# A change to a kernel

A Trainium2 kernel in raw Bass. Each change is traced through the code before it is run; then its result is given, and at the end why.

## The kernel

This version passes the check below. Parts that the changes do not touch are left out, as marked.

~~~python
from contextlib import ExitStack
import concourse.bass as bass
from concourse import mybir
F32 = mybir.dt.float32
I32 = mybir.dt.int32
BF16 = mybir.dt.bfloat16
ALU = mybir.AluOpType
ACT = mybir.ActivationFunctionType
AX = mybir.AxisListType
P = 128
# ... lines 11 to 16 stand in the diff
DECIDED = 1e-28
PASSES_MAX = 4096
FAR = 1e30
NOWHERE = 1 << 15
MSG_TO_ACC = 2
BATCH = 3
TINY = 1e-30
RMAX = bass.bass_isa.ReduceOp.max
PAD_DST = 1 << 20
AHEAD = 5
BANKED = 4
ZR = 12
SOON = AHEAD + 1
def pipeline(eng, count, unroll, head, stages, tail=0, rounds=None):
    last = max(lag for _, lag in stages)
    head = -(-head // unroll) * unroll
    counted = rounds is None
    if counted:
        rounds = (count - head - tail) // unroll
    def peeled(i):
        for stage, lag in stages:
            if 0 <= i - lag and (not counted or i - lag < count):
                stage(i - lag, (i - lag) % unroll, (i - lag) // unroll)
    for i in range(head):
        peeled(i)
    with eng.Fori(0, rounds) as r:
# ... lines 43 to 61 left out
            v = i - lag
            if 0 <= v < count:
                stage(v, v % unroll, v // unroll)
def early(item, depth):
    return isinstance(item, int) and item < depth
def gnn_moe_kernel(nc, E, x, x_turned, src_cols, dst_cols, dst_flat, dst_last, W, a_src, a_dst, gate_w, gate_b, w1, b1, w2, b2, gamma, beta, out):
    N, D = out.shape
    HEADS, DH = a_src.shape
    EXPERTS, _, F = w1.shape
    TOP = 2
    NT = -(-N // P)
    REST = N - (NT - 1) * P
    KD = D // P
    FC = F // P
    ROW = D + HEADS
    CHUNKS = -(-E // P)
    GROUPS = -(-CHUNKS // G)
    assert GROUPS * G * P > E
    TILE_SPAN = 1 << (NT - 1).bit_length()
    assert GROUPS * RING * TILE_SPAN < 1 << 24
    FULL = E // (G * P)
    VISITS = FULL + NT
    BLOCKS = -(-CHUNKS // P)
    FULL_CHUNKS = E // P
    DR, HEAD = 4, 12
    MOST = (N * TOP + EXPERTS * (P - 1)) // P
    TILES = HEAD + -(-(MOST - HEAD) // DR) * DR
    assert N * TOP // P > HEAD
    z_table = nc.dram_tensor("z_table", [NT * P, ROW], F32).ap()
    dst_rows = nc.dram_tensor("dst_rows", [BLOCKS * P * P], BF16).ap()
    norm_rows = nc.dram_tensor("norm_rows", [NT * P, D], F32).ap()
    pair_rows = nc.dram_tensor("pair_rows", [(TOP * NT + TILES) * P, D], F32).ap()
    whole = ExitStack()
    def sem(name):
        return nc.alloc_semaphore(name=name)
    def sb(ctx, name, shape, dt=F32):
        return ctx.enter_context(nc.sbuf_tensor(name, shape, dt))
    def ps(ctx, name, shape=(P, 512)):
        return ctx.enter_context(nc.psum_tensor(name, list(shape), F32))
    def over(ap, shape):
        return ap.to_broadcast(shape)
    with whole:
        xs = sb(whole, "xs", [P, NT, D])
        ident = sb(whole, "ident", [P, P])
        affine = sb(whole, "affine", [P, 2 * D])
        eps_col = sb(whole, "eps_col", [P, 1])
        share = sb(whole, "share", [P, TOP, NT])
        slot_ends = sb(whole, "slot_ends", [P, TILES, 2], I32)
        tile_expert = sb(whole, "tile_expert", [1, TILES], I32)
        b1T = sb(whole, "b1T", [P, EXPERTS, FC])
        tile_rounds = sb(whole, "tile_rounds", [1, 1], I32)
        attention = whole.enter_context(ExitStack())
        ones = sb(attention, "ones", [P, P])
        iota_p = sb(attention, "iota_p", [P, 1])
        iota_f = sb(attention, "iota_f", [P, 512])
        gate_row = sb(attention, "gate_row", [P, EXPERTS])
        mean = sb(attention, "mean", [P, NT])
        rstd = sb(attention, "rstd", [P, NT])
        ln_tmp = sb(attention, "ln_tmp", [P, 2, NT])
# ... lines 121 to 129 left out
        src_idx = sb(graph, "src_idx", [P, BLOCKS * P], I32)
        dst_col = sb(graph, "dst_col", [P, BLOCKS * P])
        visit_base = sb(graph, "visit_base", [P, VISITS])
        visit_tile = sb(graph, "visit_tile", [1, VISITS], I32)
        visit_group = sb(graph, "visit_group", [1, VISITS], I32)
        visit_word = sb(graph, "visit_word", [1, VISITS], I32)
        group_free = sb(graph, "group_free", [1, GROUPS + 1], I32)
# ... lines 137 to 150 left out
                count[0] += 1
                instruction.then_inc(semaphore, 1)
                eng.wait_ge(semaphore, base + count[0])
            return step
        apart = sem("apart")
        before_a = nc.snapshot_sems()
        a_const = sem("a_const"); a_filled = sem("a_filled"); a_masks = sem("a_masks"); a_identz = sem("a_identz")
        XC = 4
        PART = (NT - 1) // XC
        assert PART % 4 == 0
        a_x = [sem(f"a_x{i}") for i in range(XC + 1)]
        PIECE = 4
        a_piece = [a_x[0]] + [sem(f"a_piece{i}") for i in range(1, PART // PIECE)]
        a_edges = [sem(f"a_edges{i}") for i in range(3)]; a_w = sem("a_w"); a_rows = sem("a_rows"); a_late = sem("a_late"); a_last = sem("a_last")
        a_vstep = sem("a_vstep"); a_bulk = sem("a_bulk"); a_arrived = sem("a_arrived")
        a_es = sem("a_es")
        a_wprod = sem("a_wprod"); a_sums = sem("a_sums"); a_centred = sem("a_centred")
        a_xT = [sem(f"a_xT{i}") for i in range(-(-NT // PIECE))]; a_turned = sem("a_turned"); a_inverse = sem("a_inverse")
        a_last_f = sem("a_last_f"); a_last_ps = sem("a_last_ps"); a_ge = sem("a_ge"); a_cnt = sem("a_cnt")
        a_stats = sem("a_stats"); a_var = sem("a_var"); a_root = sem("a_root"); a_waug = sem("a_waug")
        a_z_ps = sem("a_z_ps")
        a_spread = sem("a_spread"); a_all = sem("a_all"); a_passes = sem("a_passes")
        a_mod = sem("a_mod"); a_mod_saved = sem("a_mod_saved")
        a_z = sem("a_z"); a_store = [sem(f"a_store{i}") for i in range(ZR)]
        with ExitStack() as ctx:
            stats = sb(ctx, "stats_a", [P, NT, 6])
            dst_raw = sb(ctx, "dst_raw", [P, BLOCKS * P], I32)
            dst_i = sb(ctx, "dst_i", [P, BLOCKS * P], I32)
            dst_mod = sb(ctx, "dst_mod", [P, BLOCKS * P], I32)
            dst_mod_h = sb(ctx, "dst_mod_h", [P, BLOCKS * P], BF16)
            wcat = sb(ctx, "wcat", [P, KD, D + 2 * HEADS])
            centred = sb(ctx, "centred", [P, KD, D + 2 * HEADS])
            wprod = sb(ctx, "wprod", [P, 2, KD, D])
            last_i = sb(ctx, "last_i", [1, FULL], I32)
            last_f = sb(ctx, "last_f", [1, FULL])
            iota_i = sb(ctx, "iota_i", [P, 512], I32)
            iota_pi = sb(ctx, "iota_pi", [P, 1], I32)
            below = sb(ctx, "below", [P, 3, 512])
            thr = sb(ctx, "thr", [P, 4])
            rows_bc = sb(ctx, "rows_bc", [P, 2 * D])
            visit_slot = sb(ctx, "visit_slot", [1, VISITS], I32)
            spread = sb(ctx, "spread", [P, 2, 3 * HEADS])
            spread_all = sb(ctx, "spread_all", [P, 2, 2 * HEADS])
            npass_f = sb(ctx, "npass_f", [P, 2])
            z_out = sb(ctx, "z_out", [P, ZR, D + 2 * HEADS])
            psA = [ps(ctx, f"psA{i}") for i in range(3)]
            psZ = [ps(ctx, f"psZa{i}") for i in range(4)]
            psW = ps(ctx, "psWa")
            block = ctx.enter_context(nc.Block())
            TABLES = 1
            EARLY = NT - PART - 4
            @block.sync
            def _(sp):
                sp.dma_start(wcat[:, :, 0:D], W).then_inc(a_w, 16)
                def load_rows(part):
                    at = slice(part * PART, min((part + 1) * PART, NT))
                    if part:
                        sp.dma_start(xs[:, at, :], x[:, at, :]).then_inc(a_x[part], 16)
                    else:
# ... lines 210 to 216 left out
                for part in range(2):
                    load_rows(part)
                    for i in range(PIECES):
                        load_turned(part * PIECES + i)
                behind = {0: (2, ()), 2: (None, (6,)), 4: (None, (7,)), 6: (None, (8,)), 8: (3, ()), 10: (4, (9,)),
                          12: (None, (10,)), 14: (None, (11, 12))}
                for to, r in ((gate_row[:, :], gate_b), (affine[:, 0:D], gamma), (affine[:, D:2 * D], beta)):
                    sp.dma_start(to, over(r.unsqueeze(0), [P, to.shape[-1]])).then_inc(a_late, 16)
                sp.dma_start(gate[:, :, :], gate_w.rearrange("(c p) e -> p c e", p=P)).then_inc(a_late, 16)
                for t in range(NT):
                    sp.wait_ge(a_z, t + 1)
                    sp.dma_start(z_table[t * P:(t + 1) * P, :], z_out[:, t % ZR, 0:ROW]).then_inc(a_store[t % ZR], 16)
                    if t in behind:
                        part, pieces = behind[t]
                        if part is not None:
                            load_rows(part)
# ... lines 233 to 241 left out
                sp.dma_start(dst_rows.rearrange("(p f) -> p f", p=P), dst_mod_h[:, :]).then_inc(a_mod_saved, 16)
# ... lines 243 to 247 left out
            def _(act):
                for i, r in enumerate((a_src, a_dst)):
                    act.dma_start(rows_bc[:, i * D:(i + 1) * D], over(r.rearrange("h d -> (h d)").unsqueeze(0), [P, D])).then_inc(a_rows, 16)
                if True:
                    act.dma_start(last_i[:, :], dst_last.unsqueeze(0)).then_inc(a_last, 16)
                def zero_sums(t, s, r):
                    at = bass.ds(t, 1)
                    nc.scalar.activation(acc[:, at, :].rearrange("p o c -> p (o c)"), over(ones[:, 0:1], [P, ROW]), ACT.Copy, scale=0.0)
                act.wait_ge(a_const, 5)
                def root(part, at):
                    act.wait_ge(a_var, part + 1)
                    nc.scalar.activation(rstd[:, at], ln_tmp[:, 0, at], ACT.Sqrt, bias=eps_col[:, 0:1]).then_inc(a_root, 1)
                root(0, slice(0, PART))
                def next_root(t, s, r):
                    if s == 8 and not (isinstance(r, int) and r >= XC):
                        part = r + 1
                        root(part, slice(XC * PART, NT) if isinstance(r, int) and r == XC - 1 else bass.ds(part * PART, PART))
                def copy_z(t, s, r):
# ... lines 266 to 272 left out
                    nc.scalar.activation(z_out[:, s % ZR, :], psZ[s % 4][:, 0:D + 2 * HEADS], ACT.Copy,
                                         scale=rstd[:, bass.ds(t, 1)]).then_inc(a_z, 1)
                pipeline(act, NT, PART, PART, [(next_root, 0), (copy_z, 0), (zero_sums, 0)], tail=PART + 1)
            @block.gpsimd
            def _(pool):
# ... lines 278 to 295 left out
                def arrive(part):
                    pool.wait_ge(a_x[part], 16)
# ... lines 298 to 320 left out
            def _(dve):
# ... lines 322 to 327 left out
                for k in range(2):
                    nc.vector.tensor_tensor(wprod[:, k, :, :], wcat[:, :, 0:D], over(rows_bc[:, k * D:(k + 1) * D].unsqueeze(1), [P, KD, D]),
# ... lines 330 to 338 left out
                def tile_stats(t, s, r):
                    nc.vector.bn_stats(stats[:, bass.ds(t, 1), :].rearrange("p o s -> p (o s)"),
                                       xs[:, bass.ds(t, 1), :].rearrange("p o c -> p (o c)")).then_inc(a_stats, 1)
                def invert(part, at, part_step):
                    dve.wait_ge(a_root, part + 1)
# ... lines 344 to 356 left out
                def next_part(t, s, r):
# ... lines 358 to 361 left out
                    at = slice(XC * PART, NT) if n == 1 else bass.ds((r + 1) * PART, PART)
# ... lines 363 to 373 left out
                def copy_es(t, s, r):
                    dve.wait_ge(a_z, t + 1)
                    nc.vector.tensor_copy(esed[:, bass.ds(t, 1), :].rearrange("p o c -> p (o c)"),
# ... lines 377 to 383 left out
                def aside(t, s, r):
# ... lines 385 to 393 left out
                    if t == TABLES + 3:
# ... lines 395 to 398 left out
                        nc.vector.tensor_scalar(below[:, 0, 0:VISITS], iota_f[:, 0:VISITS], thr[:, 2:3], None, ALU.is_ge).then_inc(a_ge, 1)
                        nc.vector.tensor_scalar(below[:, 1, 0:GROUPS], iota_f[:, 0:GROUPS], thr[:, 1:2], None, ALU.is_gt).then_inc(a_ge, 1)
                    if t == TABLES + 6:
                        dve.wait_ge(a_cnt, 2)
                        step(nc.vector.tensor_scalar(visit_base[:, :], psA[1][:, 0:VISITS], -float(P), None, ALU.mult))
                        step(nc.vector.tensor_copy(visit_tile[:, :], psA[1][0:1, 0:VISITS]))
                        step(nc.vector.scalar_tensor_tensor(out=visit_group[:, :], in0=psA[1][0:1, 0:VISITS], scalar=-1.0,
                                                            in1=iota_f[0:1, 0:VISITS], op0=ALU.mult, op1=ALU.add))
                        step(nc.vector.tensor_scalar(visit_slot[:, :], visit_group[:, :], RING - 1, None, ALU.bitwise_and))
                        step(nc.vector.tensor_copy(visit_word[:, :], visit_slot[:, :]))
                        step(nc.vector.scalar_tensor_tensor(out=visit_word[:, MSG_TO_ACC:VISITS], in0=visit_tile[:, 0:VISITS - MSG_TO_ACC],
                                                            scalar=float(RING), in1=visit_slot[:, MSG_TO_ACC:VISITS], op0=ALU.mult, op1=ALU.add))
                        step(nc.vector.scalar_tensor_tensor(out=visit_word[:, 0:VISITS - SOON], in0=visit_group[:, SOON:VISITS],
                                                            scalar=float(RING * TILE_SPAN), in1=visit_word[:, 0:VISITS - SOON], op0=ALU.mult, op1=ALU.add))
                        step(nc.vector.memset(group_free[:, 0:RING], 0))
                        step(nc.vector.tensor_tensor(group_free[:, RING - 1:GROUPS + 1], psA[2][0:1, 0:GROUPS - RING + 2],
                                                     iota_f[0:1, 0:GROUPS - RING + 2], ALU.add))
                    if t == EARLY + 5:
                        dve.wait_ge(a_edges[0], 16)
                        step(nc.vector.tensor_scalar(dst_mod[:, :], dst_raw[:, :], P - 1, None, ALU.bitwise_and))
                        nc.vector.tensor_copy(dst_mod_h[:, :], dst_mod[:, :]).then_inc(a_mod, 1)
# ... lines 420 to 432 left out
            def _(pe):
# ... lines 434 to 438 left out
                def aside(t, s, r):
                    if not isinstance(t, int):
                        return
                    if t == TABLES + 1:
                        pe.wait_ge(a_last_f, 1)
                        nc.tensor.matmul(psA[0][:, 0:FULL], ones[0:1, :], last_f[0:1, :], start=True, stop=True).then_inc(a_last_ps, 1)
                    if t == TABLES + 4:
                        pe.wait_ge(a_ge, 2)
                        nc.tensor.matmul(psA[1][:, 0:VISITS], ones[0:NT, :], below[0:NT, 0, 0:VISITS], start=True, stop=True).then_inc(a_cnt, 1)
                        nc.tensor.matmul(psA[2][:, 0:GROUPS], ones[0:NT, :], below[0:NT, 1, 0:GROUPS], start=True, stop=True).then_inc(a_cnt, 1)
                def project(t, s, r):
                    if early(t, 1):
                        pe.wait_ge(a_centred, KD)
                    if s == 0:
                        pe.wait_ge(a_turned, r + 1)
                    if not early(t, 4):
                        pe.wait_ge(a_z, t - 3)
                    for c in range(KD):
                        last = nc.tensor.matmul(psZ[s % 4][:, 0:D + 2 * HEADS], acc[:, t, c * P:(c + 1) * P],
                                                centred[:, c, :], start=c == 0, stop=c == KD - 1)
                    last.then_inc(a_z_ps, 1)
                for t in range(NT):
                    aside(t, t % PIECE, t // PIECE)
                    project(t, t % PIECE, t // PIECE)
        nc.clear_and_free_semaphores(nc.allocated_since(before_a))
        nc.all_engine_barrier()
        b_vstep = sem("b_vstep")
        b_landed = [sem(f"b_landed{i}") for i in range(RING)]
# ... lines 467 to 474 stand in the diff
        b_fstep = sem("b_fstep"); b_rden = sem("b_rden"); b_scaled = sem("b_scaled"); b_added = sem("b_added")
        b_stats = sem("b_stats"); b_var = sem("b_var")
        b_root = sem("b_root"); b_ready = sem("b_ready"); b_xn = sem("b_xn"); b_xT_ps = sem("b_xT_ps"); b_xT = sem("b_xT")
        b_log_ps = sem("b_log_ps"); b_log = sem("b_log"); b_saved = [sem(f"b_saved{i}") for i in range(4)]
        BATCHES = [range(t, t + BATCH) for t in range(0, NT - NT % BATCH - BATCH, BATCH)]
        BATCHES.append(range(BATCHES[-1].stop, NT))
        NB = len(BATCHES)
        SPANS = [(n, n + 1) for n in range(0, NB - 2, 2)] + [(n,) for n in range(NB - 2, NB)]
        SUMMED = AHEAD + 2 + MSG_TO_ACC
        CLOSES = [FULL + tiles.stop - 1 + SUMMED for tiles in BATCHES]
        WEIGHED = {CLOSES[n] + 3 + max(min(i, 2), 1) - 1: [] for n in range(NB) for i in range(BATCH)}
        for n in range(NB - 1):
            for i, t in enumerate(BATCHES[n]):
                WEIGHED[CLOSES[n] + 3 + max(i, 1) - 1].append(t)
        NORMED = {}
        for p, batches in enumerate(SPANS):
            for t in range(BATCHES[batches[0]].start, BATCHES[batches[-1]].stop):
                NORMED[max([CLOSES[batches[-1]] + 8] + [at + 1 for at in NORMED])] = (t, p)
        FINISH = max(NORMED) + 6
        XN = 4
        SH = 2 * HEADS
        PER_PASS = (b_pstep, b_nodes, b_group, *b_dst, b_rows, b_S, b_ST, b_dest, b_estep, b_arg, b_p, b_msg, b_sum, b_acc, b_es, b_fstep, b_rden,
                    b_scaled, b_added, b_stats, b_var, b_root, b_ready, b_xn, b_xT_ps, b_xT, b_log_ps, b_log, *b_saved)
        assert sorted(one.num for one in PER_PASS) == list(range(b_pstep.num, b_saved[-1].num + 1))
        PASS_STEPS = 8
        FIN_STEPS = 2 * NB + (BULK + 1) * len(SPANS)
        SR = 8
        MR = 4
        with ExitStack() as ctx:
            nodes = sb(ctx, "nodes", [P, NT, SH])
            decided = sb(ctx, "decided", [P, NT, HEADS])
            pass_tmp = sb(ctx, "pass_tmp", [P, NT, HEADS])
            passes_left = sb(ctx, "passes_left", [P, 32])
            rden_b = pass_tmp
            ring = sb(ctx, "ring", [P, RING, G, ROW])
            es_edge = sb(ctx, "es_edge", [P, 4, G, HEADS])
            S = sb(ctx, "S", [P, MR, G, P])
            ST = sb(ctx, "ST", [P, MR, G * P])
            dst_bc = sb(ctx, "dst_bc", [P, ROWS, G * P], BF16)
            earg = sb(ctx, "earg", [P, 4, 3, G * HEADS])
            msg = sb(ctx, "msg", [P, MR, G, ROW])
            psE = [ps(ctx, f"psEb{i}") for i in range(SR // BANKED)]
            psM = [ps(ctx, f"psMb{i}") for i in range(2)]
            psP = [ps(ctx, f"psPb{i}") for i in range(2)]
            psT = ps(ctx, "psTb")
            psL = ps(ctx, "psLb")
            stats = sb(ctx, "stats_b", [P, NT, 6])
            shift = sb(ctx, "shift_b", [P, NT])
            xn = sb(ctx, "xnb", [P, XN, D])
            xnT = sb(ctx, "xnTb", [P, XN, D])
            def dest_of(s):
                return psE[s // BANKED][:, (s % BANKED) * G * SH:(s % BANKED + 1) * G * SH]
            block = ctx.enter_context(nc.Block())
            @block.sync
            def _(sp):
                npass = sp.value_load(npass_i[0:1, 0:1], min_val=1, max_val=PASSES_MAX)
                with sp.Fori(0, npass) as k:
                    def uses(s):
                        return len(range(s, GROUPS, RING))
# ... lines 534 to 563 stand in the diff
                                        *((b_saved[i], 16 * len(range(i, NT, XN))) for i in range(XN)), (b_pstep, PASS_STEPS), (b_nodes, 1)):
                        sp.wait_ge(done, total)
                    sp.wait_ge(b_over, 4 * k + 4)
                    sp.sem_inc(apart, 1)
                    sp.sem_clear(range(b_pstep.num, b_saved[-1].num + 1))
                    sp.sem_inc(b_go, 1)
            @block.gpsimd
            def _(pool):
                npass = pool.value_load(npass_i[0:1, 0:1], min_val=1, max_val=PASSES_MAX)
                with pool.Fori(0, npass) as k:
                    def gather(g, s, r):
                        done = pool.value_load(group_free[0:1, bass.ds(g, 1)], min_val=0, max_val=VISITS)
                        pool.wait_ge(b_msg, done + 1)
                        pool.sem_inc(apart, 1)
                        for c in range(G):
                            at = src_idx[:, g * G + c:g * G + c + 1]
                            nc.gpsimd.indirect_dma_start(ring[:, s, c, :], None, z_table,
                                                         bass.IndirectOffsetOnAxis(ap=at, axis=0)).then_inc(b_landed[s], 16)
                    for g in range(GROUPS):
                        gather(g, g % RING, g // RING)
                    pool.drain()
                    pool.sem_inc(b_over, 1)
                    pool.wait_ge(b_go, k + 1)
            @block.vector
            def _(dve):
                step = stepper(dve, b_vstep)
                step(nc.vector.tensor_copy(nodes[:, :, 0:HEADS], esed[:, :, HEADS:SH]))
                step(nc.vector.tensor_copy(passes_left[:, 0:1], npass_i[:, :]))
                npass = dve.value_load(npass_i[0:1, 0:1], min_val=1, max_val=PASSES_MAX)
                with dve.Fori(0, npass) as k:
                    dve.sem_inc(b_msg, 1)
                    made = [0]
                    def pass_step(instruction):
                        made[0] += 1
                        instruction.then_inc(b_pstep, 1)
                        dve.wait_ge(b_pstep, made[0])
                    den = acc[:, :, D:ROW]
                    pass_step(nc.vector.tensor_scalar(decided[:, :, :], den, DECIDED, None, ALU.is_ge))
                    pass_step(nc.vector.tensor_tensor(pass_tmp[:, :, :], esed[:, :, HEADS:SH],
                                                      over(level[:, :].unsqueeze(1), [P, NT, HEADS]), ALU.add))
                    pass_step(nc.vector.scalar_tensor_tensor(out=pass_tmp[:, :, :], in0=pass_tmp[:, :, :], scalar=SLOPE,
                                                             in1=pass_tmp[:, :, :], op0=ALU.mult, op1=ALU.max))
                    pass_step(nc.vector.scalar_tensor_tensor(out=nodes[:, :, HEADS:SH], in0=decided[:, :, :], scalar=FAR,
                                                             in1=pass_tmp[:, :, :], op0=ALU.mult, op1=ALU.add))
                    pass_step(nc.vector.tensor_scalar(level[:, :], level[:, :], LEVEL, None, ALU.subtract))
                    pass_step(nc.vector.tensor_scalar(passes_left[:, 0:1], passes_left[:, 0:1], 1.0, None, ALU.subtract))
                    pass_step(nc.vector.tensor_scalar(passes_left[:, 1:2], passes_left[:, 0:1], 0.0, None, ALU.is_equal))
                    pass_step(nc.vector.tensor_scalar(passes_left[:, 2:3], passes_left[:, 1:2], -1.0, 1.0, ALU.mult, ALU.add))
                    for h in range(HEADS):
                        nc.vector.tensor_tensor(acc[:, :, h * DH:(h + 1) * DH], acc[:, :, h * DH:(h + 1) * DH],
                                                       over(decided[:, :, h:h + 1], [P, NT, DH]), ALU.mult)
                    assert made[0] == PASS_STEPS
                    nc.vector.tensor_tensor(den, den, decided[:, :, :], ALU.mult).then_inc(b_nodes, 1)
                    dve.wait_ge(b_nodes, 1)
                    dve.sem_inc(apart, 1)
                    def make_ST(v, s, r):
                        if early(v, SOON):
                            group = dve.value_load(visit_group[0:1, v:v + 1], min_val=0, max_val=GROUPS - 1)
# ... lines 622 to 628 stand in the diff
                    def one_hot(v, s, r):
                        dve.wait_ge(b_p, v + 1)
                        if not early(v, MR):
                            dve.wait_ge(b_sum, v - MR + 1)
                        nc.vector.tensor_tensor(S[:, s % MR, :, :], over(iota_f[:, 0:P].unsqueeze(1), [P, G, P]),
                                                over(psP[s % 2][:, G * HEADS:G * HEADS + G].unsqueeze(2), [P, G, P]), ALU.is_equal).then_inc(b_S, 1)
                    def e_add(v, s, r):
                        dve.wait_ge(b_es, v + 1)
                        dve.wait_ge(b_dest, min(v + BANKED - s % BANKED, VISITS))
                        dest = dest_of(s).rearrange("p (g c) -> p g c", g=G)
                        nc.vector.tensor_tensor(earg[:, s % 4, 0, :].rearrange("p (g h) -> p g h", g=G),
                                                es_edge[:, s % 4, :, :], dest[:, :, 0:HEADS], ALU.add).then_inc(b_estep, 1)
                    def e_lrelu(v, s, r):
                        dve.wait_ge(b_estep, 3 * v + 1)
                        nc.vector.scalar_tensor_tensor(out=earg[:, s % 4, 1, :], in0=earg[:, s % 4, 0, :], scalar=SLOPE,
                                                       in1=earg[:, s % 4, 0, :], op0=ALU.mult, op1=ALU.max).then_inc(b_estep, 1)
                    def e_shift(v, s, r):
                        dve.wait_ge(b_estep, 3 * v + 2)
                        dest = dest_of(s).rearrange("p (g c) -> p g c", g=G)
                        nc.vector.tensor_tensor(earg[:, s % 4, 2, :].rearrange("p (g h) -> p g h", g=G),
                                                earg[:, s % 4, 1, :].rearrange("p (g h) -> p g h", g=G),
                                                dest[:, :, HEADS:SH], ALU.subtract).then_inc(b_estep, 1)
                    def e_clamp(v, s, r):
                        dve.wait_ge(b_estep, 3 * v + 3)
                        nc.vector.tensor_scalar(earg[:, s % 4, 0, :], earg[:, s % 4, 2, :], 0.0, None, ALU.min).then_inc(b_arg, 1)
                    settled = [0]
# ... lines 655 to 658 left out
                    def finish(i):
                        for n, tiles in enumerate(BATCHES):
                            at = slice(tiles.start, tiles.stop)
                            if i == CLOSES[n]:
# ... lines 663 to 667 left out
                                if n == NB - 1:
                                    dve.wait_ge(b_rden, NB)
                                    for t in tiles:
                                        sums = acc[:, t, 0:D].rearrange("p (h d) -> p h d", h=HEADS)
                                        nc.vector.tensor_tensor(sums, sums, over(rden_b[:, t, :].unsqueeze(2), [P, HEADS, DH]), ALU.mult).then_inc(b_scaled, 1)
# ... lines 673 to 696 left out
                    def look_up(v, s, r):
                        word[0] = dve.value_load(visit_word[0:1, v:v + 1], min_val=0, max_val=GROUPS * RING * TILE_SPAN - 1)
                    def message(v, s, r):
                        slot = word[0] & (RING - 1)
                        dve.wait_ge(b_p, v + 1)
                        nc.vector.tensor_tensor(msg[:, s % MR, :, 0:D].rearrange("p g (h d) -> p g h d", h=HEADS),
                                                ring[:, bass.ds(slot, 1), :, 0:D].rearrange("p o g (h d) -> p (o g) h d", h=HEADS),
                                                over(psP[s % 2][:, 0:G * HEADS].rearrange("p (g h) -> p g h", g=G).unsqueeze(3),
                                                     [P, G, HEADS, DH]), ALU.mult).then_inc(b_msg, 1)
                    def accumulate(v, s, r):
                        if isinstance(v, int) and v + MSG_TO_ACC >= VISITS:
                            tile = dve.value_load(visit_tile[0:1, v:v + 1], min_val=0, max_val=NT - 1)
                        else:
                            tile = ((word[0] >> (RING.bit_length() - 1)) & (TILE_SPAN - 1)).with_bounds(min_val=0, max_val=NT - 1)
# ... lines 711 to 713 left out
                        at = acc[:, bass.ds(tile, 1), :].rearrange("p o c -> p (o c)")
                        nc.vector.tensor_tensor(at, at, psM[s % 2][:, 0:ROW], ALU.add).then_inc(b_acc, 1)
                    written_out(VISITS, SR, [(look_up, AHEAD + 1), (e_add, AHEAD), (make_ST, 0), (e_lrelu, AHEAD),
                                                       (accumulate, AHEAD + 1 + MSG_TO_ACC), (e_shift, AHEAD), (one_hot, AHEAD + 1),
                                                       (e_clamp, AHEAD), (message, AHEAD + 1), (finish, None)], steps=FINISH)
                    dve.wait_ge(b_acc, VISITS)
# ... lines 720 to 723 left out
            def _(act):
                npass = act.value_load(npass_i[0:1, 0:1], min_val=1, max_val=PASSES_MAX)
                with act.Fori(0, npass) as k:
                    held = []
                    def locate(v, s, r):
                        group = held.pop(0)
                        if not early(v, 2):
                            act.wait_ge(b_msg, v)
                        nc.scalar.activation(psP[s % 2][:, G * HEADS:G * HEADS + G], dst_col[:, bass.ds(group * G, G)], ACT.Identity,
                                             bias=visit_base[:, v:v + 1])
                    def open_group(v, s, r):
                        group = act.value_load(visit_group[0:1, v:v + 1], min_val=0, max_val=GROUPS - 1)
                        held.append(group)
                        slot = group & (RING - 1)
                        act.wait_ge(b_group, group + 1)
                        if not early(v, 4):
                            act.wait_ge(b_arg, v - 3)
                        nc.scalar.copy(es_edge[:, s % 4, :, :],
                                       ring[:, bass.ds(slot, 1), :, D:ROW].rearrange("p o g h -> p (o g) h")).then_inc(b_es, 1)
                    def exponent(v, s, r):
# ... lines 744 to 746 left out
                        nc.scalar.activation(msg[:, s % MR, :, D:ROW], earg[:, s % 4, 0, :].rearrange("p (g h) -> p g h", g=G),
                                             ACT.Exp)
                        nc.scalar.activation(psP[s % 2][:, 0:G * HEADS], earg[:, s % 4, 0, :], ACT.Exp).then_inc(b_p, 1)
# ... lines 750 to 780 left out
                    written_out(VISITS, SR, [(open_group, AHEAD + 2), (locate, AHEAD + 3), (exponent, AHEAD + 3), (finish, None)], steps=FINISH)
# ... lines 782 to 784 left out
            def _(pe):
                npass = pe.value_load(npass_i[0:1, 0:1], min_val=1, max_val=PASSES_MAX)
                with pe.Fori(0, npass) as k:
                    pe.wait_ge(b_nodes, 1)
                    pe.sem_inc(apart, 1)
                    def destination(v, s, r):
                        tile = pe.value_load(visit_tile[0:1, v:v + 1], min_val=0, max_val=NT - 1)
                        pe.wait_ge(b_ST, v + 1)
                        if s % BANKED == 0 and not early(v, SR):
                            pe.wait_ge(b_arg, v - SR + BANKED)
                        for c in range(G):
                            last = nc.tensor.matmul(dest_of(s)[:, c * SH:(c + 1) * SH], ST[:, s % MR, c * P:(c + 1) * P],
                                                    nodes[:, bass.ds(tile, 1), :].rearrange("p o c -> p (o c)"),
                                                    start=True, stop=True)
                        last.then_inc(b_dest, 1)
                    def weigh(v, s, r):
                        pe.wait_ge(b_msg, v + 2)
                        pe.wait_ge(b_S, v + 1)
                        if not early(v, 2):
                            pe.wait_ge(b_acc, v - 1)
                        for c in range(G):
                            last = nc.tensor.matmul(psM[s % 2][:, 0:ROW], S[:, s % MR, c, :], msg[:, s % MR, c, :],
                                                    start=c == 0, stop=c == G - 1)
# ... lines 808 to 826 left out
                    written_out(VISITS, SR, [(destination, 0), (weigh, AHEAD + 1), (finish, None)], steps=FINISH)
# ... lines 828 to 836 left out
        with ExitStack() as ctx:
# ... lines 838 to 843 left out
            total = sb(ctx, "total", [P, EXPERTS, NT])
# ... lines 845 to 873 left out
            def _(pool):
                for n, (k, lo, hi) in enumerate(LISTS):
# ... lines 876 to 878 left out
                    nc.gpsimd.tensor_tensor(high[:, n % LR, 0:hi - lo, 0, :], high[:, n % LR, 0:hi - lo, 2, :],
                                            over(tile_h[:, lo:hi].unsqueeze(2), [P, hi - lo, TILES]), ALU.mult).then_inc(c_by_tile, 1)
# ... lines 881 to 891 left out
            def _(pe):
# ... lines 893 to 901 left out
                for n, (k, lo, hi) in enumerate(LISTS):
# ... lines 903 to 905 left out
                    def place(t):
                        return nc.tensor.matmul(psL[k][:, 0:2 * TILES], low[:, n % LR, bass.ds(t, 1), :].rearrange("p o f -> p (o f)"),
                                                high[:, n % LR, bass.ds(t, 1), 0:2, :].rearrange("p o a j -> p (o a j)"),
# ... lines 909 to 919 left out
            def _(dve):
# ... lines 921 to 924 left out
                rev = over(reverse[:, :].unsqueeze(1), [P, NT, EXPERTS])
                wide = [P, NT, EXPERTS]
                for k in range(TOP):
                    step(nc.vector.tensor_reduce(top[:, k, :], logits[:, :, :], AX.X, ALU.max))
                    step(nc.vector.tensor_tensor(work[:, :, :], logits[:, :, :], over(top[:, k, :].unsqueeze(2), wide), ALU.is_equal))
                    step(nc.vector.tensor_tensor(work[:, :, :], work[:, :, :], rev, ALU.mult))
                    step(nc.vector.tensor_reduce(best[:, :], work[:, :, :], AX.X, ALU.max))
                    step(nc.vector.tensor_tensor(hot[:, k, :, :], rev, over(best[:, :].unsqueeze(2), wide), ALU.is_equal))
# ... lines 933 to 937 left out
                nc.vector.tensor_tensor(taken[:, :, :], taken[:, :, :], over(valid[:, :].unsqueeze(2), wide), ALU.mult).then_inc(c_taken, 1)
# ... lines 939 to 945 left out
                for i, (lo, hi) in enumerate(((0, HALF), (HALF, NT))):
                    step(nc.vector.tensor_copy(total[:, :, lo:hi],
                                               psN[i][:, 0:(hi - lo) * EXPERTS].rearrange("p (t e) -> p e t", e=EXPERTS)))
                flat = "p e t -> p (e t)"
                step(nc.vector.tensor_tensor_scan(upto[:, :, :].rearrange(flat), resets[:, :, :].rearrange(flat),
                                                  total[:, :, :].rearrange(flat), 0.0, ALU.mult, ALU.add))
                step(nc.vector.tensor_tensor(total[:, :, :], upto[:, :, :], total[:, :, :], ALU.subtract))
                shift = P.bit_length() - 1
# ... lines 954 to 958 left out
                step(nc.vector.tensor_scalar(tile_rounds[:, :], tile_rounds[:, :], DR.bit_length() - 1, None, ALU.arith_shift_right))
                step(nc.vector.tensor_tensor(tiles_f[:, 2, :], tiles_f[:, 1, :], tiles_f[:, 0, :], ALU.subtract))
                step(nc.vector.tensor_scalar(tiles_f[:, 3, :], tiles_f[:, 2, :], float(P), None, ALU.mult))
                step(nc.vector.tensor_tensor(total[:, :, :], total[:, :, :], over(tiles_f[:, 3, :].unsqueeze(2), [P, EXPERTS, NT]), ALU.add))
                for i, (lo, hi) in enumerate(((0, HALF), (HALF, NT))):
                    step(nc.vector.tensor_tensor(work[:, lo:hi, :], total[:, :, lo:hi].rearrange("p e t -> p t e"),
# ... lines 965 to 977 left out
                for n, (k, lo, hi) in enumerate(LISTS):
# ... lines 979 to 983 left out
                    nc.vector.tensor_tensor(high[:, n % LR, 0:hi - lo, 2, :], over(iota_h[:, 0:TILES].unsqueeze(1), tall),
                                            over(slot_ps[:, k, 1, lo:hi].unsqueeze(2), tall), ALU.is_equal).then_inc(c_eq, 1)
                    nc.vector.tensor_tensor(low[:, n % LR, 0:hi - lo, :], over(iota_h[:, :].unsqueeze(1), flat),
                                            over(slot_ps[:, k, 0, lo:hi].unsqueeze(2), flat), ALU.is_equal).then_inc(c_low, 1)
# ... lines 988 to 1008 left out
        def load_rounds(eng):
            return eng.value_load(tile_rounds[0:1, 0:1], min_val=1, max_val=(TILES - HEAD) // DR)
# ... lines 1011 to 1016 left out
        with ExitStack() as ctx:
# ... lines 1018 to 1040 left out
            def _(pool):
                def fetch(j, s, r):
# ... lines 1043 to 1046 left out
                    nc.gpsimd.indirect_dma_start(rows_sb[:, s, :], None, norm_rows,
                                                 bass.IndirectOffsetOnAxis(ap=src_sb[:, s, :], axis=0)).then_inc(d_rows[s], 16)
                def put(j, s, r):
# ... lines 1050 to 1052 left out
                    nc.gpsimd.indirect_dma_start(pair_rows, bass.IndirectOffsetOnAxis(ap=dst_sb[:, s, :], axis=0),
# ... lines 1054 to 1060 left out
            def _(pe):
# ... lines 1062 to 1078 left out
                def down(j, s, r):
                    e = pe.value_load(tile_expert[0:1, bass.ds(j, 1)], min_val=0, max_val=EXPERTS - 1)
# ... lines 1081 to 1083 left out
                    for f in range(FC):
                        w2_f = w_all[:, bass.ds(e, 1), KD * F + f * D:KD * F + (f + 1) * D].rearrange("p o f -> p (o f)")
# ... lines 1086 to 1089 left out
            def _(act):
                def copy_w1(j, s, r):
                    e = act.value_load(tile_expert[0:1, bass.ds(j, 1)], min_val=0, max_val=EXPERTS - 1)
# ... lines 1093 to 1095 left out
                    nc.scalar.copy(w1_sb[:, s % 2, :, :].rearrange("p c f -> p (c f)"),
                                   w_all[:, bass.ds(e, 1), 0:KD * F].rearrange("p o f -> p (o f)")).then_inc(d_w1, 1)
                    if not early(j, DR):
                        act.wait_ge(d_y, j - DR + 1)
                    act.dma_start(b2_sb[:, s, :], over(b2[bass.ds(e, 1), :], [P, D])).then_inc(d_b2[s], 16)
                def relu(j, s, r):
                    e = act.value_load(tile_expert[0:1, bass.ds(j, 1)], min_val=0, max_val=EXPERTS - 1)
# ... lines 1103 to 1105 left out
                    for f in range(FC):
                        last = nc.scalar.activation(hid[:, s % 2, f, :], psH[s % 2][:, f * P:(f + 1) * P], ACT.Relu,
                                                    bias=b1T[:, bass.ds(e, 1), f:f + 1].rearrange("p o f -> p (o f)"))
# ... lines 1109 to 1111 left out
            def _(dve):
                def copy_src(j, s, r):
                    if not early(j, DR):
                        dve.wait_ge(d_rows[s], 16 * r)
                    nc.vector.tensor_copy(src_sb[:, s, :], slot_ends[:, bass.ds(j, 1), 0]).then_inc(d_src, 1)
                def copy_dst(j, s, r):
                    if not early(j, DR):
                        dve.wait_ge(d_stored[s], 16 * r)
                    nc.vector.tensor_copy(dst_sb[:, s, :], slot_ends[:, bass.ds(j, 1), 1]).then_inc(d_dst, 1)
# ... lines 1121 to 1133 left out
                def add_beta(j, s, r):
                    if isinstance(j, int):
                        lo, hi = NT * j // HEAD, NT * (j + 1) // HEAD
                        nc.vector.tensor_tensor(xs[:, lo:hi, :], xs[:, lo:hi, :],
                                                over(affine[:, D:2 * D].unsqueeze(1), [P, hi - lo, D]), ALU.add)
# ... lines 1139 to 1144 left out
        with ExitStack() as ctx:
# ... lines 1146 to 1151 left out
            def _(act):
# ... lines 1153 to 1155 left out
                def spread_shares(t, s, r):
                    if not early(t, DG):
                        act.wait_ge(e_ps, t - DG + 1)
                    nc.scalar.activation(diag[:, s % DG, 0, :], ident[:, :], ACT.Copy, scale=share[:, 0, bass.ds(t, 1)]).then_inc(e_diag, 1)
# ... lines 1160 to 1198 left out
            def _(pool):
                def spread_second(t, s, r):
                    if not early(t, DG):
                        pool.wait_ge(e_ps, t - DG + 1)
                    nc.gpsimd.tensor_tensor(diag[:, s % DG, 1, :], ident[:, :], over(share[:, 1, bass.ds(t, 1)], [P, P]), ALU.mult).then_inc(e_diag2, 1)
                def finish(t, s, r):
                    pool.wait_ge(e_unit, t + 1)
                    nc.gpsimd.tensor_tensor(y[:, s, :], y[:, s, :], xs[:, bass.ds(t, 1), :].rearrange("p o c -> p (o c)"), ALU.add).then_inc(e_y, 1)
# ... lines 1207 to 1209 left out
            def _(sp):
                def load(t, s, r):
# ... lines 1212 to 1216 left out
                    else:
                        sp.dma_start(got[:, s, 0:TOP, :], pairs[bass.ds(t * P, P), :, :]).then_inc(e_got[s], 16)
                def store(t, s, r):
# ... lines 1220 to 1223 left out
                    else:
                        sp.dma_start(out[bass.ds(t * P, P), :], y[:, s, :]).then_inc(e_out[s], 16)
# ... lines 1226 to 1232 left out
def kernel(**inputs):
# ... lines 1234 to 1247 left out
    laid = {
# ... lines 1249 to 1253 left out
        "dst_last": ends["dst"][:edges // (G * P) * G * P].reshape(-1, G * P)[:, -1],
# ... lines 1255 to 1260 left out
    for name, a in laid.items():
        a = _np.ascontiguousarray(a)
        arrays[f"in_{name}_dram"] = a
        args.append(nc.dram_tensor(f"in_{name}_dram", a.shape, _mybir.dt.from_np(a.dtype), kind="ExternalInput").ap())
    out = nc.dram_tensor("out_0_dram", inputs["x"].shape, _mybir.dt.float32, kind="ExternalOutput").ap()
# ... lines 1266 to 1268 left out
~~~

## The check

Each version is built for the chip and then run in the instruction-level simulator with its race detector on. The run must end, and the outputs must be finite and agree with the reference within bounds. A version can fail by a data race, a semaphore race, a deadlock, NaN or inf, wrong values, a read of memory that it has not written, or a refusal by the build. The simulator fills memory that was never written with NaN and refuses most reads of bytes that still belong to an earlier tile.

## Change 1, to the kernel above

~~~diff
--- before.py
+++ after.py
@@ -11,6 +11,7 @@
 G = 4
 RING = 4
 ROWS = 8
+LOADED = 4
 SLOPE = 0.01
 EPS = 1e-5
 LEVEL = 64.0
@@ -467,8 +468,9 @@
         b_over = sem("b_over"); b_go = sem("b_go")
         b_pstep = sem("b_pstep"); b_nodes = sem("b_nodes")
         b_group = sem("b_group")
-        PAIRED, PAIRS = ROWS // 2, -(-GROUPS // 2)
-        b_dst = [sem(f"b_dst{i}") for i in range(PAIRED)]; b_rows = sem("b_rows")
+        PARTED, PARTS = ROWS // LOADED, -(-GROUPS // LOADED)
+        assert PARTS * LOADED * G <= BLOCKS * P
+        b_dst = [sem(f"b_dst{i}") for i in range(PARTED)]; b_rows = sem("b_rows")
         b_S = sem("b_S"); b_ST = sem("b_ST")
         b_dest = sem("b_dest"); b_estep = sem("b_estep"); b_arg = sem("b_arg"); b_p = sem("b_p")
         b_msg = sem("b_msg"); b_sum = sem("b_sum"); b_acc = sem("b_acc"); b_es = sem("b_es")
@@ -534,30 +536,30 @@
                     def relay(g, s, r):
                         sp.wait_ge(b_landed[s], 16 * G * (k * uses(s) + r + 1))
                         sp.nop().then_inc(b_group, 1)
-                    def load_pair(g, at):
-                        sp.dma_start(dst_bc[:, 2 * at:2 * at + 2, :].rearrange("p o f -> p (o f)"),
-                                     over(dst_rows[bass.ds(g * (G * P), 2 * G * P)].unsqueeze(0), [P, 2 * G * P])).then_inc(b_dst[at], 16)
-                    def replace_pair(g, at):
-                        done = sp.value_load(group_free[0:1, g + 1 - ROWS + RING:g + 2 - ROWS + RING], min_val=1, max_val=VISITS)
+                    def load_rows_of(part, at):
+                        sp.dma_start(dst_bc[:, LOADED * at:LOADED * (at + 1), :].rearrange("p o f -> p (o f)"),
+                                     over(dst_rows[bass.ds(part * (LOADED * G * P), LOADED * G * P)].unsqueeze(0), [P, LOADED * G * P])).then_inc(b_dst[at], 16)
+                    def replace_rows_of(part, at):
+                        freed = (part - PARTED + 1) * LOADED - 1 + RING
+                        done = sp.value_load(group_free[0:1, freed:freed + 1], min_val=1, max_val=VISITS)
                         sp.wait_ge(b_ST, done)
-                        load_pair(g, at)
-                    def relay_pair(at, r):
-                        sp.wait_ge(b_dst[at], 16 * (r + 1))
+                        load_rows_of(part, at)
+                    def relay_rows_of(part):
+                        sp.wait_ge(b_dst[part % PARTED], 16 * (part // PARTED + 1))
                         sp.nop().then_inc(b_rows, 1)
-                    for at in range(PAIRED):
-                        load_pair(2 * at, at)
-                    for at in range(PAIRED - 1):
-                        relay_pair(at, 0)
+                    for part in range(PARTED):
+                        load_rows_of(part, part)
+                    relay_rows_of(0)
                     for g in range(GROUPS):
-                        pair = g // 2 + PAIRED - 1
-                        if g % 2 == 0 and pair < PAIRS:
-                            relay_pair(pair % PAIRED, pair // PAIRED)
+                        part = g // LOADED + 1
+                        if g % LOADED == 1 and part < PARTS:
+                            relay_rows_of(part)
                         relay(g, g % RING, g // RING)
-                        if g % 2 and g // 2 + PAIRED < PAIRS:
-                            replace_pair(g + ROWS - 1, g // 2 % PAIRED)
-                    for at in range(PAIRED):
-                        sp.wait_ge(b_dst[at], 16 * len(range(at, PAIRS, PAIRED)))
-                    for done, total in ((b_group, GROUPS), (b_rows, PAIRS), (b_S, VISITS), (b_ST, VISITS), (b_dest, VISITS), (b_estep, 3 * VISITS),
+                        if g % LOADED == LOADED - 1 and g >= LOADED and g // LOADED + 1 < PARTS:
+                            replace_rows_of(g // LOADED + 1, (g // LOADED + 1) % PARTED)
+                    for at in range(PARTED):
+                        sp.wait_ge(b_dst[at], 16 * len(range(at, PARTS, PARTED)))
+                    for done, total in ((b_group, GROUPS), (b_rows, PARTS), (b_S, VISITS), (b_ST, VISITS), (b_dest, VISITS), (b_estep, 3 * VISITS),
                                         (b_arg, VISITS), (b_p, VISITS), (b_msg, VISITS + 1), (b_sum, VISITS), (b_acc, VISITS), (b_es, VISITS),
                                         (b_fstep, FIN_STEPS), (b_rden, NB), (b_scaled, NT), (b_added, NB), (b_stats, NT), (b_var, len(SPANS)),
                                         (b_root, len(SPANS)), (b_ready, len(SPANS)), (b_xn, NT), (b_xT_ps, NT), (b_xT, NT), (b_log_ps, NT), (b_log, NT),
@@ -622,7 +624,7 @@
                         else:
                             group = (word[0] >> (RING * TILE_SPAN).bit_length() - 1).with_bounds(min_val=0, max_val=GROUPS - 1)
                         slot = group & (ROWS - 1)
-                        dve.wait_ge(b_rows, (group >> 1) + 1)
+                        dve.wait_ge(b_rows, (group >> (LOADED.bit_length() - 1)) + 1)
                         if not early(v, MR):
                             dve.wait_ge(b_dest, v - MR + 1)
                         nc.vector.tensor_scalar(ST[:, s % MR, :], dst_bc[:, bass.ds(slot, 1), :].rearrange("p o f -> p (o f)"), iota_p[:, 0:1], None, ALU.is_equal).then_inc(b_ST, 1)
~~~

### Trace

1. Hunks in the order of the diff.
 - Constants: `LOADED = 4` is new; `G = 4`, `RING = 4` and `ROWS = 8` stay.
 - Semaphores: `PAIRED, PAIRS` (4, GROUPS/2 rounded up) become `PARTED, PARTS` (2, GROUPS/4 rounded up). `b_dst` shrinks from 4 semaphores to 2, and an assert on the length of `dst_rows` is added.
 - SP program: `load_pair`, `replace_pair` and `relay_pair` become `load_rows_of`, `replace_rows_of` and `relay_rows_of`. These touch `dst_bc` slots, `dst_rows` offsets, the `group_free` index, `b_dst`, `b_rows` and `b_ST`. The places in the `g` loop where relay and replace happen change, as do the closing totals.
 - DVE `make_ST`: the wait on `b_rows` goes from `(group >> 1) + 1` to `(group >> 2) + 1`.

2. Semaphore numbering. Does the contiguity assert still hold? `PER_PASS` spreads `*b_dst`, whatever its length. The list and the allocations shrink together, so `sorted(...) == list(range(...))` remains true and `sem_clear` covers both remaining semaphores.

3. Bounds of `dst_rows`. One part reads LOADED * G * P = 2048 elements at part * 2048. The last part ends at PARTS * 2048. The tensor has BLOCKS * P * P elements, so the requirement is PARTS * 16 <= BLOCKS * 128. PARTS * 16 is CHUNKS rounded up to 16, and BLOCKS * 128 is CHUNKS rounded up to 128. The bound holds, and the new assert states it. The whole tensor is stored by the `dst_rows.rearrange("(p f) -> p f", p=P)` DMA in the earlier block.

4. Slots. `load_rows_of(part, at)` writes `dst_bc[:, 4*at:4*at+4, :]`. Part 0 (groups 0-3) goes to slots 0-3, part 1 (groups 4-7) to slots 4-7, part 2 (groups 8-11) to slots 0-3. The reader uses `slot = group & (ROWS - 1)`: group 8 reads slot 0, group 11 slot 3, group 5 slot 5. These agree. Each partition's row is 2048 bf16 values on both sides, and no dtype cast is made, so the SP queue is legal for it.

5. Reuse guard. Is the `group_free` index the right one?
 - From `group_free[:, RING - 1:GROUPS + 1]` = `psA[2][...]` + `iota_f`, entry RING - 1 + j counts the visits of groups below j. Entry g therefore counts visits of groups up to g - RING, which matches `gather`.
 - For part 2, `freed` = (2 - 2 + 1) * 4 - 1 + 4 = 7, which counts visits of groups 0-3. These are exactly the groups in slots 0-3.
 - For part 3, `freed` = 11, visits of groups up to 7, again the right set.
 - For the last part, the index is 4 * (PARTS - 1) - 1 <= GROUPS - 2, inside the tensor.
 - `sp.wait_ge(b_ST, done)` then stands before the overwrite, and `b_ST` is raised by each reading instruction. No write-after-read race arises here.

6. Could that wait itself block? The first replace is at g = 7, after `relay(7, 3, 1)`. Relay 7 needs gather 7 landed, and gather 7 waits `b_msg` for `group_free[7]` + 1, which includes the messages of all visits of groups 0-3. A message waits `b_p` for its own visit, which follows that visit's `ST`. The wait on `b_ST` is already met at that point, so it blocks nothing.

7. Order of relay and load on SP, by hand, for the first pass with `b_dst` at 0.
 - Before the loop: `load_rows_of(0, 0)` will bring `b_dst[0]` to 16, and `load_rows_of(1, 1)` will bring `b_dst[1]` to 16. `relay_rows_of(0)` waits `b_dst[0]` >= 16 * (0 // 2 + 1) = 16. It is met, and `b_rows` = 1.
 - g = 0: g % 4 is 0, so only `relay(0)`.
 - g = 1: part = 0 + 1 = 1, and `relay_rows_of(1)` waits `b_dst[1]` >= 16. It is met, and `b_rows` = 2.
 - g = 2: `relay(2)`.
 - g = 3: g % 4 == 3, but `g >= LOADED` is 3 >= 4, false. No load is issued.
 - g = 4: `relay(4)`.
 - g = 5: part = 5 // 4 + 1 = 2, and g % 4 == 1. If 2 < PARTS, `relay_rows_of(2)` waits `b_dst[2 % 2]` = `b_dst[0]` >= 16 * (2 // 2 + 1) = 32.

8. Who raises `b_dst[0]` from 16 to 32? The only increments of `b_dst` are in `load_rows_of`. Its second call on `at` = 0 is `replace_rows_of(2, 0)`, under `g % LOADED == LOADED - 1 and g >= LOADED`, first true at g = 7, with part = 7 // 4 + 1 = 2. That call comes after the g = 5 wait in the same SP program. SP stands at g = 5 and never issues the load it waits for. The semaphore stays at 16.

9. Is it a slip in the reading of the offsets? A general trip repeats it. At g = 4m + 1 the relay is of part m + 1; at g = 4m + 3 the load is of the same part m + 1. For m >= 1, the relay always precedes its own load. At m = 0 it works only because part 1 was preloaded. In the old code, pair 4 was loaded at g = 1 and relayed at g = 2, with g // 2 + 3 = 4, so the load came first there.

10. Does the run reach this? PARTS > 2 requires GROUPS > 8, that is CHUNKS > 32, or E of 4096 or more. E is not printed. `PART % 4 == 0`, with PART = (NT - 1) // 4 and the transfers `behind` up to tile 14, together with `EARLY = NT - PART - 4`, points to NT of at least 17 and so more than 2048 nodes. A graph of that size with under 4096 edges would make the replacement machinery idle. Several replacements are to be expected.

11. What the other engines do. SP has relayed groups 0-4 only, so `b_group` stops at 5. ACT `open_group` for group 5 waits `b_group` >= 6. DVE starves at `e_add` on `b_es`. Pool stops at a later `gather` on `b_msg`. None of them can increment `b_dst[0]`, so the cycle cannot open from outside.

12. The rest, briefly. The DVE wait `(group >> 2) + 1` matches the relay order: group 8 waits for 3. The totals `(b_rows, PARTS)` and `16 * len(range(at, PARTS, PARTED))` match the loads that the loop would issue. Storage of `dst_bc` is unchanged.

13. Weighing. Slots, guard and bounds are right, and no race or bad read appears before the stop. The relay of part 2 at g = 5 precedes its load at g = 7 on the same sequencer, on every schedule, provided only that there are more than eight groups. The forecast is a hang, in the first pass.

Verdict before the run: it deadlocks (chance of passing: 3 in 100).

### Result

The version deadlocked.

~~~text
DeadlockException: Deadlock detected!
simulate(): machine quiescent with 7 timeline(s) still parked — deadlock:
  Core 0: SP waits for an instruction of its own.
  The program has branches, so an instruction said to be still to come may never run.
  Core 0: SP is stuck at I-1462 (EventSemaphore): b_dst0 (Sem111) is 16 and must be >= 32. SP I-1429 (DMACopy, kernel.py:540) adds 16 on each pass of its loop, and SP is stuck in that loop at I-1462; 50 more instructions would add to it.
  Core 0: PL is stuck at I-4557 (EventSemaphore, just before kernel.py:582): b_msg (Sem120) is 3 and must be >= 4. DVE I-14496 (RegisterMove, just before kernel.py:603) adds 1 on each pass of its loop, and DVE is stuck in that loop at I-14783; 451 more instructions would add to it.
  Core 0: PE is stuck at I-59631 (EventSemaphore, just before kernel.py:798): b_ST (Sem115) is 8 and must be >= 9. DVE I-14535 (TensorScalarPtr, kernel.py:630) adds 1 on each pass of its loop, and DVE is stuck in that loop at I-14783; 450 more instructions would add to it.
  Core 0: ACT is stuck at I-42713 (Activation, kernel.py:749): b_arg (Sem118) is 3 and must be >= 4. DVE I-14669 (TensorScalarPtr, kernel.py:655) adds 1 on each pass of its loop, and DVE is stuck in that loop at I-14783; 450 more instructions would add to it.
  Core 0: DVE is stuck at I-14783 (EventSemaphore, just before kernel.py:630): b_rows (Sem113) is 2 and must be >= 3. SP I-1432 (EventSemaphore, just after kernel.py:540) adds 1 on each pass of its loop, and SP is stuck in that loop at I-1462; 100 more instructions would add to it.
~~~

## Trying a fix

Step 8 found it: SP's b_dst0 at 16, needing 32, is the g = 5 relay of part 2 before its own load. The load must move to g = 3; moving the relay past g = 7 fails, since PL's gather 6 needs DVE's ST of group 8 first.

~~~diff
--- before.py
+++ after.py
@@ -556,6 +556,6 @@
                             relay_rows_of(part)
                         relay(g, g % RING, g // RING)
-                        if g % LOADED == LOADED - 1 and g >= LOADED and g // LOADED + 1 < PARTS:
-                            replace_rows_of(g // LOADED + 1, (g // LOADED + 1) % PARTED)
+                        if g % LOADED == LOADED - 1 and g // LOADED + PARTED < PARTS:
+                            replace_rows_of(g // LOADED + PARTED, g // LOADED % PARTED)
                     for at in range(PARTED):
                         sp.wait_ge(b_dst[at], 16 * len(range(at, PARTS, PARTED)))
~~~

Part 2 is now loaded after relay(3) and relayed at g = 5; part m + 1 is loaded at 4m - 1 and relayed at 4m + 1. The guard still counts groups up to 4m - 1. The new risk is that the b_ST wait comes earlier, but those visits need only groups already relayed. Every part is still loaded once, so the totals stand. A margin in left-out lines is the remaining doubt. Chance of passing: 93 in 100.

The patched version passed the check.

The run confirms that the new order of load and relay ends with right outputs; the patched version was not run on a chip. The patch cures the fault: each replaced part is loaded one block of groups sooner, and SP meets the `b_ST` wait before it relays the next group. Parts of four groups are kept, and the relay's place is unchanged. That a later relay alone fails was not run; it rests on the code and the hang. The try says that the load must move to g = 3, which is too strict: by the code, a load of part 2 after `relay(4)` would also precede its relay at g = 5; that placing was not run.

## Why change 1 failed

The rule comes from the code and the message: a wait must not precede, on its own sequencer, every increment that could still satisfy it. Before the change the order protected these lines: a pair was loaded after an odd g and relayed at the next even g. A chip would hang too (not run); the Trainium skill's page on debugging hangs names unsatisfiable semaphore waits as a cause.

The trace in hindsight. Steps 7 and 8 decided it, and they hold.

Step 11 is false in "DVE starves at `e_add` on `b_es`": DVE stops on `b_rows`, 2 against 3. ACT stops on `b_arg`, 3 against 4, rather than on `b_group` >= 6.

Step 10 is false in "E of 4096 or more": CHUNKS > 32 needs E of at least 4097. Its claim that replacements occur was a guess, as E is not printed; the message settles it.

Step 6 tested only the `b_ST` wait and missed that the load at g = 7 lies behind relays that cannot finish while DVE waits for part 2 at visit 8. The patched version issues that load at g = 3, ahead of them.

To carry over. When loads, their relays and the reads behind them are regrouped into larger parts, write out for the first replaced part the trip that issues its load, the trip that waits for it, and the visit that needs it. Then check that the load can be reached while the reader is still blocked.
